# A change to a kernel

A Trainium2 kernel in raw Bass. Each change is traced through the code before it is run; then its result is given, and at the end why.

## The inputs

The reference program's inputs, by name, type and shape:

~~~text
x: float32 [6250, 256]
src: int32 [106250]
dst: int32 [106250]
edge_weight: float32 [106250]
L0_gnn_weight: float32 [256, 256]
L0_gnn_bias: float32 [256]
L1_gnn_W: float32 [256, 256]
L1_gnn_b: float32 [256]
L1_gnn_mag_w: float32 [1, 256]
L1_gnn_mag_b: float32 [1]
L1_gnn_attn_w: float32 [1, 512]
L2_gnn_W: float32 [256, 256]
L2_gnn_a: float32 [1, 512]
L3_gnn_w_neigh: float32 [256, 256]
L3_gnn_w_self: float32 [256, 256]
L3_gnn_b_self: float32 [256]
~~~

## The kernel

This version passes the check below. Parts that the changes do not touch are left out, as marked.

~~~python
from contextlib import ExitStack
import concourse.bass as bass
from concourse import mybir
P = 128
F32 = mybir.dt.float32
BF16 = mybir.dt.bfloat16
I32 = mybir.dt.int32
ALU = mybir.AluOpType
ACT = mybir.ActivationFunctionType
AX = mybir.AxisListType
N, D, E = 6250, 256, 106250
NB = -(-N // P)
TAIL = N - (NB - 1) * P
ET = -(-E // P)
EC = -(-ET // P)
W = D + 3
# ... lines 17 to 19 left out
S_REAL = ET + NB - 1
ITERS = -(-S_REAL // RING)
S = ITERS * RING
# ... lines 23 to 29 left out
ACC_BANKS = 4
SLOTS = 40
GR = 20
NG = S // GR
TURNS = S // SLOTS
BATCH = 5
HOTS = 10
CMP = 10
SUBS = GR // BATCH
OWN = 4
# ... lines 40 to 42 left out
KEEP = 8
LAST = 64
# ... lines 45 to 50 left out
def gnn_program(nc, x, src, dst, edge_weight, w0, bias0, w1, b1, mag_w, mag_b, attn_w, w2, a2,
                w_neigh, w_self, b_self, out):
    with ExitStack() as ctx:
# ... lines 54 to 56 left out
        def sem(name):
            if name not in sems:
                sems[name] = ctx.enter_context(nc.semaphore(name))
            return sems[name]
        X = sb("X", [P, NB, D])
        H = sb("H", [P, NB, W])
        A = sb("A", [P, NB, W])
        G = sb("G", [P, RING, W])
        onehot = sb("onehot", [P, RING, P])
        plain = sb("plain", [P, RING, P], BF16)
        src_tab = sb("src_tab", [P, S + RING], I32)
        dst_tab = sb("dst_tab", [P, S])
# ... lines 69 to 74 stand in the diff
        ix = sb("ix", [P, 2 * RING], I32)
        iota_node = sb("iota_node", [P, P])
        iota_part = sb("iota_part", [P, 1])
        ident = sb("ident", [P, P])
        wT = {n: sb(n, [P, 2, D]) for n in ("w0T", "w1T", "w2T", "wnT", "wsT")}
        zero_col = sb("zero_col", [P, 1])
        wide_rows = sb("wide_rows", [P, 4, D])
# ... lines 82 to 84 left out
        u_parts = wide["bb"].bitcast(BF16)
        vT = onehot[:, :, :].rearrange("p k e -> p (k e)")[:, 0:UN * D].rearrange("p (k d) -> p k d", k=UN)
        junk = G[:, 0:UN, 0:D]
# ... lines 88 to 91 left out
        cols = sb("cols", [P, 36, NB])
# ... lines 93 to 95 left out
        x_flat = X[:, :, :].rearrange("p b d -> p (b d)")
        g2 = x_flat[:, 0:RING * W].rearrange("p (k w) -> p k w", k=RING)
        o = RING * W
        oht = x_flat[:, o:o + RING * P].rearrange("p (k e) -> p k e", k=RING)
        o += RING * P
        plain2 = x_flat[:, o:o + RING * P // 2].bitcast(BF16).rearrange("p (k e) -> p k e", k=RING)
        o += RING * P // 2
        junk0 = x_flat[:, o:o + 2 * D].rearrange("p (k d) -> p k d", k=2)
        o += 2 * D
        assert o <= NB * D
# ... lines 106 to 108 left out
        table = nc.dram_tensor("table", [NB * P, W], F32, kind="Internal").ap()
        rows_dram = nc.dram_tensor("rows_dram", [S, P], BF16, kind="Internal").ap()
# ... lines 111 to 116 stand in the diff
        turned = [psum[:, k % 4, 0:D] for k in range(UN)]
        product = [psum[:, 4 + k % 4, 0:D] for k in range(UN)]
        ncol = {}
        def col(name):
            if name not in ncol:
                ncol[name] = len(ncol)
                assert len(ncol) <= 36
            return cols[:, ncol[name], :]
        def colb(name, b):
            c = col(name)
            return c[:, bass.ds(b, 1)]
# ... lines 128 to 137 stand in the diff
        equal = g_flat[:, RSW // 2:RSW // 2 + GR * P // 2].bitcast(BF16).rearrange("p (k e) -> p k e", k=GR)
        assert RSW % 2 == 0 and RSW // 2 + GR * P // 2 <= RING * W
# ... lines 140 to 142 left out
        dst_rows = plain_flat[:, 0:2 * BATCH * P].rearrange("p (m k e) -> p m k e", m=2, k=BATCH)
        hot_t = spare[:, 0:BATCH * P].bitcast(BF16).rearrange("p (m k e) -> p m k e", m=2, k=BATCH)
# ... lines 145 to 148 left out
        assert 2 * CW <= RING * P and CW // 2 <= 5 * P
# ... lines 150 to 162 left out
        same_g = e_flat[:, 10 * GR + 6:10 * GR + 8]
# ... lines 164 to 168 left out
        iota_s = a_flat[:, EC * S:EC * S + S]
# ... lines 170 to 183 left out
        for name in ("dst", "src"):
            rows_i[name] = h_flat[:, o:o + EC * P].bitcast(I32).rearrange("p (c e) -> p c e", c=EC)
# ... lines 186 to 191 left out
        tno_i = h_flat[:, o:o + EC].bitcast(I32)
        tno = h_flat[:, o + 8:o + 8 + EC]
        prev_i = h_flat[:, o + 16:o + 16 + EC].bitcast(I32)
        prev_b = h_flat[:, o + 24:o + 24 + EC].bitcast(I32)
        last_b = h_flat[:, o + 32:o + 32 + EC].bitcast(I32)
        t_start = h_flat[:, o + 40:o + 40 + EC]
        t_end = h_flat[:, o + 48:o + 48 + EC]
        iota_i = h_flat[:, o + 64:o + 64 + S].bitcast(I32)
        o += 64 + S
        wraw = h_flat[:, o:o + 4 * 2 * D].rearrange("p (n c d) -> p n c d", n=4, c=2)
        o += 8 * D
        row_a, row_b = h_flat[0:1, o:o + S + 1], h_flat[0:1, o + S + 1:o + 2 * S + 2]
        assert o + 2 * S + 2 <= NB * W and EC * S + S <= NB * W
        FULL = (ET - 1) // P
        WHOLE = ET - 1 - FULL * P
        REST = E - (ET - 1) * P
# ... lines 208 to 213 stand in the diff
                for k in range(UN):
# ... lines 215 to 218 left out
        class Chain:
            def __init__(self, eng, name):
                self.eng, self.sem, self.n, self.turn, self.each = eng, sem(name), 0, None, 0
            def __call__(self, ins):
                ins.then_inc(self.sem, 1)
                self.n += 1
                self.eng.wait_ge(self.sem, self.n if self.turn is None else self.turn * self.each + self.n)
            def loop_begin(self, i, each):
                self.turn, self.each, self.first = i, each, self.n
# ... lines 228 to 239 stand in the diff
        def batch_in(eng, q, i, j, ahead=0):
            eng.wait_ge(sem(f"batch_in{j}"), i * (16 * BATCH) + 16 * BATCH * (q * TURNS + 1 + ahead))
        def blk(t, b, lo=0, hi=D):
            return t[:, bass.ds(b, 1), lo:hi].rearrange("p b d -> p (b d)")
        @block.sync
        def _(sp):
# ... lines 246 to 254 left out
            with nc.allow_non_contiguous_dma(reason="one number of each tile"):
# ... lines 256 to 264 left out
            sp.dma_start(wide["bb"], bias0.rearrange("(p d) -> p d", p=1).to_broadcast([P, D])).then_inc(sem("weights_in"), 16)
            for name, row in (("mag", mag_w), ("at_s", attn_w[:, 0:D]), ("at_t", attn_w[:, D:2 * D])):
                sp.dma_start(wide[name], row.to_broadcast([P, D])).then_inc(sem("vectors_in"), 16)
            sp.dma_start(mag_b_col[:, :], mag_b.rearrange("(p d) -> p d", p=1).to_broadcast([P, 1])).then_inc(sem("weights_in"), 16)
            sp.wait_ge(sem("x_padded"), 1)
            sp.dma_start(X[:, 0:NB - 1, :], x[0:(NB - 1) * P, :].rearrange("(b p) d -> p b d", p=P)).then_inc(sem("x_in"), 16)
            sp.dma_start(X[0:TAIL, NB - 1, :], x[(NB - 1) * P:N, :]).then_inc(sem("x_in"), 16)
# ... lines 272 to 274 left out
            def steps_of(first):
                return nc.values_load_multi_w_load_instructions(
                    b_tab[0:1, bass.ds(first, RING)], engines=(mybir.EngineType.SP,), min_val=0, max_val=LAST + NB - 1)[1]
            def store_sum0(i, v, k):
                out_ = sums_dram[bass.ds(block_of(sp, v), 1)]
                sp.wait_ge(sem("added"), i * RING + (ACC_BANKS + k + 1))
                sp.sem_inc(sem("sp_go"), 1)
                sp.dma_start(out_.rearrange("o p w -> (o p) w"), running[:, k % KEEP, :],
                             cond=v >> 6).then_inc(sem(f"stored{k % KEEP}"), 16)
            def store_sums0():
                with sp.Fori(0, ITERS) as i:
                    vs = steps_of(i * RING)
                    for k in range(RING):
# ... lines 288 to 315 stand in the diff
                sp.dma_start(rows_dram[c * P:c * P + n, :], rows_out[0:n, c, :]).then_inc(sem("steps_out"), 16)
                sp.dma_start(cuts_dram[c * P:c * P + n, :], cuts_out[0:n, c, 0:P + 1]).then_inc(sem("steps_out"), 16)
# ... lines 318 to 323 stand in the diff
                sp.dma_start(running[:, KEEP - 1, D:W], x[0:P, 0:W - D]).then_inc(sem("running_full"), 16)
            store_sums0()
            sp.wait_ge(sem("steps_out"), 16 * (2 * EC + 2))
            sums_back(0)
            sp.wait_ge(sem("x_padded"), 2)
# ... lines 329 to 334 stand in the diff
                    sp.dma_start(row, links_dram[n:n + 1, :]).then_inc(sem("links_in"), 16)
# ... lines 336 to 351 stand in the diff
            sp.wait_ge(sem("out_stored"), 32)
        @block.gpsimd
        def _(pool):
# ... lines 355 to 360 left out
            def gather_group(i, each, shift, slots, ix0):
                for k in range(RING):
                    if k % HALF == 0:
                        pool.wait_ge(sem("ix_ready"), i * (each // HALF) + ((shift + k) // HALF + 1))
                    pool.wait_ge(sem("slot_used"), i * each + (shift + k + 1))
                    pool.sem_inc(sem("pool_go"), 1)
                    pool.indirect_dma_start(slots[:, k, :], None, table,
# ... lines 368 to 373 stand in the diff
                    pool.indirect_dma_start(ring[:, s % SLOTS, :], None, table,
                                            bass.IndirectOffsetOnAxis(src_tab[:, s:s + 1], 0)
                                            ).then_inc(sem(f"batch_in{s // BATCH % (SLOTS // BATCH)}"), 16)
            def gathers_layer0():
                with pool.Fori(0, ITERS // 2) as i:
# ... lines 379 to 381 left out
            def stage(n, source):
                pool.wait_ge(sem("v_ready"), n + 1)
                with pool.Fori(0, OUTER) as i:
                    for k in range(UN):
                        pool.wait_ge(sem("turned_kept"), i * UN + (n * NB + k + 1))
                        pool.sem_inc(sem("pool_go"), 1)
                        pool.tensor_copy(staged[:, k, :], blk(source, i * UN + k)).then_inc(sem("staged"), 1)
            pool.wait_ge(sem("table_stored"), 16)
            gathers_layer0()
            stage(0, A)
# ... lines 392 to 405 left out
        def _(pe):
            pe.sem_inc(sem("slot_used"), 2 * RING)
            pe.sem_inc(sem("used"), SLOTS)
# ... lines 409 to 434 left out
            def transform(n, weight, bias=None):
                def turn(b, k, j):
                    pe.wait_ge(sem("staged"), j + 1)
                    pe.wait_ge(sem("turned_kept"), j + (UN - 2))
                    for c in range(2):
                        ins = pe.transpose(turned[k][:, c * P:c * P + P], staged[:, k, c * P:c * P + P], ident[:, :])
                    ins.then_inc(sem("turned"), 1)
# ... lines 442 to 456 left out
            def sum_step0(i, each, shift, slots, k):
                pe.wait_ge(sem("hot"), i * each + (shift + k + 1 + 2 * RING))
                pe.wait_ge(sem("added"), i * each + (shift + k + 1))
# ... lines 460 to 462 left out
            def sum_step(q, i, k):
                if q < 2:
                    pe.wait_ge(sem("hot_w"), i * SLOTS + (q * S + GR + k + 1))
                elif k % BATCH == 0:
                    pe.wait_ge(sem("hot_1"), i * (SLOTS // BATCH) + (k // BATCH + 1))
                    batch_in(pe, q, i, k // BATCH)
                pe.wait_ge(sem("sum_added"), i * SLOTS + (q * S + k + 1))
                pe.matmul(psum[:, k % ACC_BANKS, 0:W], hots[:, k % HOTS, :], ring[:, k, :],
                          start=True, stop=True).then_inc(sem("used"), 1)
# ... lines 472 to 478 left out
            def own_blocks(first):
                vs = nc.values_load_multi_w_load_instructions(
                    b_tab[0:1, bass.ds(first, RING)], engines=(mybir.EngineType.PE,), min_val=0, max_val=LAST + NB - 1)[1]
                return [block_of(pe, v) for v in vs]
            def own_row(i, shift, bs, k):
# ... lines 484 to 486 left out
                pe.matmul(psum[:, 4 + k % 2, 0:D + 1], oht[:, k, :], blk(H, bs[k], 0, D + 1),
                          start=True, stop=True).then_inc(sem("own_row"), 1)
            def sums_layer0():
# ... lines 490 to 493 left out
                with pe.Fori(0, ITERS // 2) as i:
# ... lines 495 to 499 left out
                            sum_step0(i, 2 * RING, g * RING, g_of[g], k)
# ... lines 501 to 516 stand in the diff
                pe.transpose(psum[0:GR, 4, 0:P], cand, ident[:, :]).then_inc(sem("scores_t"), 1)
            def turn_ends(n):
                pe.wait_ge(sem("ends"), n)
                pe.sem_inc(sem("pe_go"), 1)
                pe.transpose(psum[0:1, 5, 0:GR], run_max[:, P - 1:P], ident[0:GR, 0:GR])
                pe.transpose(psum[0:1, 5, GR:2 * GR], back_max[:, 0:1], ident[0:GR, 0:GR]).then_inc(sem("ends_t"), 1)
# ... lines 523 to 527 left out
            def turn_maxima(n):
                pe.wait_ge(sem("maxima"), n)
                pe.sem_inc(sem("pe_go"), 1)
                pe.transpose(psum[:, 7, 0:GR], run_max, ident[0:GR, 0:GR]).then_inc(sem("maxima_t"), 1)
# ... lines 532 to 535 left out
            def softmax_sums():
# ... lines 537 to 545 left out
                def turn(i, last):
                    for h in range(2):
                        on = not (last and h)
                        n = i * 2 + (h + 2)
                        for k in range(GR):
                            sum_step(0, i, h * GR + k)
                            if on and k == 8:
                                turn_scores(n)
                            if on and k == 10:
                                turn_ends(n)
                            if on and k == 12:
                                turn_links(n)
                            if on and k == 14:
# ... lines 559 to 568 stand in the diff
                    own_batch(1, 0, 0, m, m)
                def turn(i, last):
                    for h in range(2):
                        for k in range(GR):
                            sum_step(1, i, h * GR + k)
# ... lines 574 to 585 stand in the diff
            transform(0, wT["w0T"])
            if LAYERS > 1:
# ... lines 588 to 597 left out
        def _(act):
            chain = Chain(act, "act_step")
            def func(out_, in_, f, **kw):
                kw.setdefault("bias", zero_col[:, 0:1])
                return act.activation(out_, in_, f, **kw)
# ... lines 603 to 606 left out
            def keep_turned(n):
                with act.Fori(0, OUTER) as i:
# ... lines 609 to 612 left out
            def indices(i, each, shift, half, ix0=0):
                act.wait_ge(sem("slot_used"), i * each + (shift + half * HALF + HALF))
                act.copy(ix[:, ix0 + half * HALF:ix0 + half * HALF + HALF],
                         src_tab[:, bass.ds(i * each + (shift + half * HALF), HALF)]).then_inc(sem("ix_ready"), 1)
            def weigh0(i, each, shift, k, par=0):
                act.wait_ge(sem("slot_used"), i * each + (shift + k + 1 + RING))
# ... lines 619 to 626 left out
            def weigh(q, i, t):
                if t % CMP == 0:
                    act.wait_ge(sem("equal_in"), i * (SLOTS // CMP) + (q * (S // CMP) + t // CMP + 1))
                act.wait_ge(sem("used"), i * SLOTS + (SLOTS + q * S + t + 1 - HOTS))
                func(hots[:, t % HOTS, :], equal[:, t % GR, :], ACT.Identity,
                     scale=cg[t // GR][:, t % GR:t % GR + 1]).then_inc(sem("hot_w"), 1)
            def dst_rows_in(i, first):
                act.wait_ge(sem("hot_t"), i * (2 * SUBS) + (first + 1))
                act.sem_inc(sem("act_go"), 1)
                m = first % 2
                act.dma_start(dst_rows[:, m, :, :],
                              rows_dram[bass.ds(i * SLOTS + first * BATCH, BATCH), :].rearrange("(o k) e -> o k e", o=1)
                              .to_broadcast([P, BATCH, P])).then_inc(sem(f"dst_rows{m}"), 16)
            def weighted(q):
                if q == 1:
                    act.wait_ge(sem("table_stored"), 48)
                    for first in range(SUBS):
                        dst_rows_in(0, first)
                group_coefs(q, 0, 0)
                def turn(i, last):
                    for h in range(2):
                        for k in range(GR):
                            if q == 1 and k in (0, 3, 7, 11) and not (last and h):
                                dst_rows_in(i, SUBS + h * SUBS + (0, 3, 7, 11).index(k))
# ... lines 651 to 660 stand in the diff
            def relu_norm(n):
                act.wait_ge(sem("rstd_ready"), n + 1)
                with act.Fori(0, OUTER) as i:
                    for k in range(UN):
                        b = i * UN + k
                        ins = func(blk(H, b), blk(X, b), ACT.Relu, bias=colb("nmr", b), scale=colb("rstd", b))
                    ins.then_inc(sem("h_ready"), 1)
                chain.eng.wait_ge(sem("h_ready"), OUTER * (n + 1))
            def square_sums(source, name, go, n, done):
                act.wait_ge(sem(go), n)
                with act.Fori(0, OUTER) as i:
                    for k in range(UN):
# ... lines 673 to 675 left out
                        ins = func(vT[:, k, :], blk(source, b), ACT.Square, accum_out=colb(name, b))
# ... lines 677 to 719 left out
            def node_func(n, out_, in_, f, **kw):
                act.wait_ge(sem("arg_ready"), n)
                func(out_, in_, f, **kw).then_inc(sem("value_ready"), 1)
# ... lines 723 to 778 left out
        def _(dve):
            chain = Chain(dve, "vec_step")
            ts, tt, stt = dve.tensor_scalar, dve.tensor_tensor, dve.scalar_tensor_tensor
# ... lines 782 to 794 left out
            dve.sem_inc(sem("added"), ACC_BANKS)
            dve.sem_inc(sem("hot"), 2 * RING)
            dve.sem_inc(sem("own_used"), 2)
            dve.sem_inc(sem("sum_added"), ACC_BANKS)
# ... lines 799 to 818 left out
            for c in range(EC):
                ins = ts(pick[:, c, :], iota_s, t_start[:, c:c + 1], None, ALU.is_ge)
            chain(ins)
            for c in range(EC):
                ins = stt(pick[:, c, :], iota_s, t_end[:, c:c + 1], pick[:, c, :], ALU.is_le, ALU.mult)
# ... lines 824 to 829 left out
            for h in range(2):
# ... lines 831 to 835 left out
                chain(tt(iota_s[:, a:z], iota_s[:, a:z], psum[:, 6 + h, 0:SH], ALU.subtract))
                chain(stt(dst_tab[:, a:z], iota_s[:, a:z], -float(P), psum[:, h, 0:SH], ALU.mult, ALU.add))
                chain(tt(own_out[:, a:z], own_out[:, a:z], psum[:, h, 0:SH], ALU.is_equal))
# ... lines 839 to 844 stand in the diff
            dve.sem_inc(sem("tables_kept"), 1)
            chain(ts(own_out, own_out, -1.0, BIG, ALU.add, ALU.mult))
            dve.wait_ge(sem("dst_turned"), 1)
            for c in range(EC):
# ... lines 849 to 874 left out
            def layernorm(n):
                sweep(dve, chain, lambda b, k: dve.bn_stats(out=blk(stats, b, 0, 6), in_=blk(X, b)))
# ... lines 877 to 881 left out
                chain(stt(col("t2"), col("t2"), 0.25, col("t2"), ALU.mult, ALU.mult))
                chain(stt(mv[:, :, 1], col("t1"), 1.0 / D, col("t2"), ALU.mult, ALU.add))
# ... lines 884 to 886 left out
                stt(col("nmr"), mv[:, :, 0], -1.0, col("rstd"), ALU.mult, ALU.mult).then_inc(sem("rstd_ready"), 1)
                dve.wait_ge(sem("h_ready"), OUTER * (n + 1))
            def compare(out_, first, n):
                return tt(out_, iota_node[:, :].rearrange("p (o n) -> p o n", o=1).to_broadcast([P, n, P]),
                          dst_tab[:, bass.ds(first, n)].rearrange("p (s o) -> p s o", o=1).to_broadcast([P, n, P]),
                          ALU.is_equal)
            def add_sum0(i, each, shift, k):
                dve.wait_ge(sem("slot_used"), i * each + (2 * RING + shift + k + 1))
                dve.wait_ge(sem(f"stored{k % KEEP}"), i * (each // KEEP * 16) + ((shift + k) // KEEP * 16 + 16))
# ... lines 896 to 909 stand in the diff
            def ring_in(q, i, h):
                for j in range(SUBS):
                    batch_in(dve, q, i, h % 2 * SUBS + j, h // 2)
            def guard(out_, in_, least=MIN_NORM ** 2):
                chain(ts(out_, in_, least, None, ALU.max))
# ... lines 915 to 925 left out
            def rows(source, k_scale, b):
                return ts(blk(source, b), blk(source, b), colb(k_scale, b), None, ALU.mult)
            dve.wait_ge(sem("x_in"), 32)
            layernorm(0)
            dve.wait_ge(sem("x2_ready"), 1)
            dve.memset(H[:, :, AUX2:W], 0.0)
# ... lines 932 to 973 left out
            dve.wait_ge(sem(f"stored{KEEP - 1}"), 16)
# ... lines 975 to 989 left out
            dve.wait_ge(sem("sums_back"), 16)
# ... lines 991 to 1100 left out
            dve.wait_ge(sem("x_in"), 64)
            sweep(dve, chain, lambda b, k: stt(blk(X, b), blk(A, b), colb("t1", b), blk(X, b), ALU.mult, ALU.add))
            def best_scores(i, h):
                ring_in(0, i, h)
                at = ring[:, h % 2 * GR:h % 2 * GR + GR, :]
                chain(tt(tg, at[:, :, AUX3], not_own[:, bass.ds(i * SLOTS + h * GR, GR)], ALU.add))
                tt(cand, tg, at[:, :, AUX2], ALU.max).then_inc(sem("scores"), 1)
# ... lines 1108 to 1113 left out
            def row_links(i, h):
# ... lines 1115 to 1122 left out
                tt(link_out, back_row[:, 1:GR + 1], no_link[:, bass.ds(s0 + 1, GR)], ALU.add).then_inc(sem("links"), 1)
# ... lines 1124 to 1126 left out
            def group_maxima(i, h):
                dve.wait_ge(sem("links_t"), i * 2 + (h + 1))
                chain(dve.tensor_copy(links, psum[0:GR, 6, 0:2]))
                chain(dve.tensor_tensor_scan(back_max, cut[:, 0:P], psum[0:GR, 4, 0:P], links[:, 0:1], ALU.add, ALU.max))
                dve.tensor_tensor_scan(run_max[:, ::-1], cut[:, 1:P + 1][:, ::-1], back_max[:, ::-1], links[:, 1:2],
                                       ALU.add, ALU.max).then_inc(sem("maxima"), 1)
            def softmax_exponents(i, h):
                dve.wait_ge(sem("maxima_t"), i * 2 + (h + 1))
                dve.wait_ge(sem("coef_ready"), i * 2 + (h + 1))
                tt(zg[h % 2], ring[:, h % 2 * GR:h % 2 * GR + GR, AUX2], psum[:, 7, 0:GR],
                   ALU.subtract).then_inc(sem("z_ready"), 1)
            def fade_first(i, h):
                dve.wait_ge(sem("fade_t"), i * 2 + (h + 1))
                chain(stt(fade_1, psum[:, 7, P:P + 1], -1.0, is_first[:, bass.ds(i * 2 + h, 1)], ALU.add, ALU.mult))
                chain(ts(same_g[:, h:h + 1], fade_1, 1.0, same_tab[:, bass.ds(i * SLOTS + h * GR, 1)], ALU.add, ALU.mult))
            def softmax_sums():
                dve.wait_ge(sem("links_in"), 16 * 5)
                equals(0, 0, 0)
                equals(0, 0, CMP)
                best_scores(0, 0)
                row_maxima(0, 0)
                row_links(0, 0)
                group_maxima(0, 0)
# ... lines 1150 to 1158 stand in the diff
                                equals(0, i, (h + 1) * GR)
                            if k == 6:
                                best_scores(i, h + 1)
                            if k == 8:
                                row_maxima(i, h + 1)
                            if k == 10:
                                row_links(i, h + 1)
                            if k == 12:
                                group_maxima(i, h + 1)
                            if k == 14:
# ... lines 1169 to 1184 stand in the diff
                chain(dve.tensor_copy(col("t0"), col("u")))
# ... lines 1186 to 1189 left out
                dve.sem_inc(sem("u_parts"), 1)
            def turned_hots(i, first):
                dve.wait_ge(sem(f"dst_rows{first % 2}"), i * (16 * SUBS) + 16 * (first // 2 + 1))
                dve.wait_ge(sem("own_done"), i * (2 * SUBS) + (first + 1))
                ts(hot_t[:, first % 2, :, :].rearrange("p k e -> p (k e)"),
                   dst_rows[:, first % 2, :, :].rearrange("p k e -> p (k e)"), iota_part[:, 0:1], None,
                   ALU.is_equal).then_inc(sem("hot_t"), 1)
            def leaky_exponents(i, h):
                ring_in(1, i, h)
                dve.wait_ge(sem("own_done"), i * (2 * SUBS) + (2 + SUBS * (h + 1)))
                dve.tensor_reduce(tg, psum[:, 4 + h % 2, 0:GR * OWN].rearrange("p (k c) -> p k c", c=OWN)[:, :, 0:3], AX.X,
                                  ALU.add).then_inc(sem("own_taken"), 1)
                dve.wait_ge(sem("own_taken"), i * 2 + (h + 3))
                chain(tt(tg, tg, ring[:, h % 2 * GR:h % 2 * GR + GR, AUX2], ALU.add))
                chain(ts(cand, tg, -0.2, None, ALU.mult))
                dve.wait_ge(sem("coef_ready"), i * 2 + (NG + h + 1))
                stt(zg[h % 2], tg, -1.0, cand, ALU.mult, ALU.min).then_inc(sem("z_ready"), 1)
            def scored_sums():
                for first in range(SUBS):
                    turned_hots(0, first)
                equals(1, 0, 0)
                equals(1, 0, CMP)
# ... lines 1212 to 1219 stand in the diff
                                turned_hots(i, SUBS + h * SUBS + k // 4)
                            if k == 2:
                                equals(1, i, (h + 1) * GR)
                            if k == 15:
# ... lines 1224 to 1238 stand in the diff
                    compare(hots[:, j % 2 * BATCH:j % 2 * BATCH + BATCH, :], i * SLOTS + j * BATCH,
                            BATCH).then_inc(sem("hot_1"), 1)
# ... lines 1241 to 1254 stand in the diff
                dve.sem_inc(sem("v_ready"), 1)
                scalar_func(chain.eng.tensor_copy(col("t0"), col("mag")))
                keep_products(1, lambda b, k: dve.tensor_copy(blk(H, b), product[k]))
# ... lines 1258 to 1261 left out
                chain(stt(col("t1"), col("mag"), 1.5, col("t1"), ALU.mult, ALU.mult))
# ... lines 1263 to 1271 left out
                chain(dve.memset(back_row[:, GR:GR + 1], -BIG))
# ... lines 1273 to 1278 stand in the diff
                sweep(dve, chain, lambda b, k: stt(blk(A, b), blk(A, b), colb("t0", b), blk(H, b), ALU.mult, ALU.add))
# ... lines 1280 to 1289 left out
                chain(ts(col("t4"), col("t4"), 0.95, -1.0, ALU.mult, ALU.add))
# ... lines 1291 to 1298 stand in the diff
                dve.wait_ge(sem("vectors_in"), 16 * 5)
# ... lines 1300 to 1302 left out
                dve.memset(H[:, :, AUX], 1.0)
# ... lines 1304 to 1319 stand in the diff
                dve.wait_ge(sem("table_stored"), 64)
# ... lines 1321 to 1332 stand in the diff
        "L1_gnn_mag_b", "L1_gnn_attn_w", "L2_gnn_W", "L2_gnn_a", "L3_gnn_w_neigh", "L3_gnn_w_self", "L3_gnn_b_self"]
def kernel(**inputs):
# ... lines 1335 to 1339 left out
    for name in _INS:
        a = _np.ascontiguousarray(inputs[name])
        arrays[f"in_{name}"] = a
        args.append(nc.dram_tensor(f"in_{name}", a.shape, mybir.dt.from_np(a.dtype), kind="ExternalInput").ap())
    args.append(nc.dram_tensor("out_0", (N, D), F32, kind="ExternalOutput").ap())
    gnn_program(nc, *args)
    return _run(nc, [arrays], core_ids=[0]).results[0]["out_0"]
~~~

## The check

Each version is built for the chip and then run in the instruction-level simulator with its race detector on. The run must end, and the outputs must be finite and agree with the reference within bounds. A version can fail by a data race, a semaphore race, a deadlock, NaN or inf, wrong values, a read of memory that it has not written, or a refusal by the build. The simulator fills memory that was never written with NaN and refuses most reads of bytes that still belong to an earlier tile.

## Change 1, to the kernel above

~~~diff
--- before.py
+++ after.py
@@ -69,6 +69,7 @@
         w_tab = sb("w_tab", [P, S])
         misc = sb("misc", [P, S])
         b_tab = misc[0:1, 0:S].bitcast(I32)
+        block_tab = misc[64:65, 0:S].bitcast(I32)
         same_tab = sb("same_tab", [P, S])
         bias_row = {"b1": misc[32:33, 0:D], "bs": misc[32:33, D:2 * D]}
         ones_row = misc[32:33, 2 * D:2 * D + P]
@@ -111,6 +112,7 @@
         cuts_dram = nc.dram_tensor("cuts_dram", [S, P + 1], BF16, kind="Internal").ap()
         links_dram = nc.dram_tensor("links_dram", [3, CW], BF16, kind="Internal").ap()
         own_dram = nc.dram_tensor("own_dram", [P, S], F32, kind="Internal").ap()
+        x_dram = nc.dram_tensor("x_dram", [NB * P, D], F32, kind="Internal").ap()
         sums_dram = nc.dram_tensor("sums_dram", [NB, P, W], F32, kind="Internal").ap()
         psum = ctx.enter_context(nc.psum_tensor("psum", [P, 8, 512], F32))
         hot_bank = [psum[:, 6 + h, :].bitcast(BF16).rearrange("p (k e) -> p k e", k=HALF) for h in range(2)]
@@ -128,10 +130,10 @@
         a_flat = A[:, :, :].rearrange("p b w -> p (b w)")
         h_flat = H[:, :, :].rearrange("p b w -> p (b w)")
         running = a_flat[:, 0:KEEP * W].rearrange("p (k w) -> p k w", k=KEEP)
-        ring = a_flat[:, KEEP * W:(KEEP + SLOTS) * W].rearrange("p (k w) -> p k w", k=SLOTS)
-        run_max = a_flat[0:GR, (KEEP + SLOTS) * W:(KEEP + SLOTS) * W + P]
-        back_max = a_flat[0:GR, (KEEP + SLOTS) * W + P:(KEEP + SLOTS) * W + 2 * P]
-        assert (KEEP + SLOTS) * W + 2 * P <= NB * W
+        ring = x_flat[:, 0:SLOTS * W].rearrange("p (k w) -> p k w", k=SLOTS)
+        run_max = x_flat[0:GR, SLOTS * W:SLOTS * W + P]
+        back_max = x_flat[0:GR, SLOTS * W + P:SLOTS * W + 2 * P]
+        assert SLOTS * W + 2 * P <= NB * D
         g_flat = G[:, :, :].rearrange("p k w -> p (k w)")
         RSW = NG * (P + 1)
         cuts = g_flat[0:GR, 0:RSW // 2].bitcast(BF16).rearrange("p (g e) -> p g e", g=NG)
@@ -208,6 +210,10 @@
         def block_of(eng, v):
             return nc.s_assert_within(eng.snap(v & (LAST - 1)), 0, NB - 1,
                                       skip_runtime_bounds_check_because="set-up clamps the steps' blocks to NB - 1")
+        def blocks_at(engine, first, n):
+            return nc.values_load_multi_w_load_instructions(
+                block_tab[0:1, bass.ds(first, n)], engines=(engine,), min_val=0, max_val=NB - 1,
+                skip_runtime_bounds_check_because="set-up clamps the steps' blocks to NB - 1")[1]
         block = ctx.enter_context(nc.Block())
         def sweep(eng, chain, step, then=None):
             with eng.Fori(0, OUTER) as i:
@@ -228,12 +234,6 @@
             def loop_end(self, turns):
                 assert self.n - self.first == self.each, self.n - self.first
                 self.n = self.first + turns * self.each
-                self.turn = None
-            def last_turn(self, i, turns):
-                self.turn, self.first = i, self.n - turns * self.each
-                self.n = self.first
-            def last_end(self, turns):
-                self.n += turns * self.each
                 self.turn = None
         def landed(eng, i, shift, k):
             eng.wait_ge(sem(f"gathered{k + shift % (2 * RING)}"), i * 16 + 16 * (shift // (2 * RING) + 1))
@@ -288,28 +288,8 @@
                         store_sum0(i, vs[k], k)
                 for j in range(KEEP):
                     sp.wait_ge(sem(f"stored{j}"), 16 + 16 * S // KEEP)
-            def store_sum(q, i, v, k):
-                out_ = sums_dram[bass.ds(block_of(sp, v), 1)]
-                sp.wait_ge(sem("sum_added"), i * SLOTS + (q * S + ACC_BANKS + k + 1))
-                sp.sem_inc(sem("sp_go"), 1)
-                sp.dma_start(out_.rearrange("o p w -> (o p) w"), running[:, k % KEEP, :],
-                             cond=v >> 6).then_inc(sem(f"kept{k % KEEP}"), 16)
-            def store_sums(q):
-                def turn(i):
-                    for k0 in range(0, SLOTS, CMP):
-                        vs = nc.values_load_multi_w_load_instructions(
-                            b_tab[0:1, bass.ds(i * SLOTS + k0, CMP)], engines=(mybir.EngineType.SP,),
-                            min_val=0, max_val=LAST + NB - 1)[1]
-                        for k in range(k0, k0 + CMP):
-                            store_sum(q, i, vs[k - k0], k)
-                with sp.Fori(0, TURNS) as i:
-                    turn(i)
-                for j in range(KEEP):
-                    sp.wait_ge(sem(f"kept{j}"), 16 + 16 * (q + 1) * S // KEEP)
             def sums_back(n):
                 sp.dma_start(A[:, :, :], sums_dram.rearrange("b p w -> p b w")).then_inc(sem("sums_back"), 16)
-            for j in range(KEEP):
-                sp.sem_inc(sem(f"kept{j}"), 16)
             sp.wait_ge(sem("rows_kept"), 1)
             for c in range(EC):
                 n = min(P, S - c * P)
@@ -318,6 +298,12 @@
             sp.dma_start(own_dram, own_out).then_inc(sem("steps_out"), 16)
             sp.dma_start(links_dram.rearrange("(o n) s -> o n s", o=1), links_out).then_inc(sem("steps_out"), 16)
             store_table(0)
+            def keep_x(q):
+                sp.wait_ge(sem("x_ready"), q + 1)
+                sp.dma_start(x_dram.rearrange("(b p) d -> p b d", p=P), X[:, :, :]).then_inc(sem("x_kept"), 16)
+            def x_back(q):
+                sp.wait_ge(sem("used"), SLOTS + (q + 1) * S)
+                sp.dma_start(X[:, :, :], x_dram.rearrange("(b p) d -> p b d", p=P)).then_inc(sem("x_in"), 16)
             for j in range(KEEP):
                 sp.dma_start(running[:, j, 0:D], x[0:P, :]).then_inc(sem(f"stored{j}"), 16)
             with nc.allow_non_contiguous_dma(reason="three columns"):
@@ -329,6 +315,7 @@
             sp.dma_start(X[:, 0:NB - 1, :], x[0:(NB - 1) * P, :].rearrange("(b p) d -> p b d", p=P)).then_inc(sem("x_in"), 16)
             sp.dma_start(X[0:TAIL, NB - 1, :], x[(NB - 1) * P:N, :]).then_inc(sem("x_in"), 16)
             if LAYERS > 1:
+                keep_x(0)
                 store_table(1)
                 sp.dma_start(cuts, cuts_dram.rearrange("(g r) e -> r g e", r=GR)).then_inc(sem("links_in"), 16)
                 for n, row in enumerate((no_link, no_pass, no_back)):
@@ -336,16 +323,15 @@
                 sp.dma_start(not_own, own_dram).then_inc(sem("links_in"), 16)
                 for name, row in (("a_src", a2[:, 0:D]), ("a_dst", a2[:, D:2 * D])):
                     sp.dma_start(wide[name], row.to_broadcast([P, D])).then_inc(sem("vectors_in"), 16)
-                store_sums(0)
-                sums_back(1)
+                x_back(0)
             if LAYERS > 2:
+                keep_x(1)
                 store_table(2)
-                store_sums(1)
-                sums_back(2)
+                x_back(1)
             if LAYERS > 3:
+                keep_x(2)
                 store_table(3)
-                store_sums(2)
-                sums_back(3)
+                x_back(2)
             sp.wait_ge(sem("x_final"), 1)
             sp.dma_start(out[0:(NB - 1) * P, :].rearrange("(b p) d -> p b d", p=P), X[:, 0:NB - 1, :]).then_inc(sem("out_stored"), 16)
             sp.dma_start(out[(NB - 1) * P:N, :], X[0:TAIL, NB - 1, :]).then_inc(sem("out_stored"), 16)
@@ -368,6 +354,7 @@
                                             bass.IndirectOffsetOnAxis(ix[:, ix0 + k:ix0 + k + 1], 0)
                                             ).then_inc(sem(f"gathered{k + ix0}"), 16)
             def gathers(q):
+                pool.wait_ge(sem("x_kept"), 16 * (q + 1))
                 for s in range(S):
                     if s % BATCH == 0:
                         pool.wait_ge(sem("used"), q * S + s + BATCH)
@@ -501,16 +488,14 @@
                 for k in range(RING):
                     sum_step0(0, 2 * RING, S - RING, G, k)
             def own_batch(q, i, h, m, first):
-                vs = nc.values_load_multi_w_load_instructions(
-                    b_tab[0:1, bass.ds(i * SLOTS + first * BATCH, BATCH)], engines=(mybir.EngineType.PE,),
-                    min_val=0, max_val=LAST + NB - 1)[1]
+                vs = blocks_at(mybir.EngineType.PE, i * SLOTS + first * BATCH, BATCH)
                 if m == 0:
                     pe.wait_ge(sem("own_taken"), i * 2 + (first // SUBS + 1))
                 pe.wait_ge(sem("hot_t"), i * (2 * SUBS) + (first + 3))
                 for k in range(BATCH):
                     c = m * BATCH + k
                     ins = pe.matmul(psum[:, 4 + h, c * OWN:c * OWN + P], hot_t[:, first % 2, k, :],
-                                    u_parts[:, bass.ds(block_of(pe, vs[k]) * OWN, P)], start=True, stop=True)
+                                    u_parts[:, bass.ds(vs[k] * OWN, P)], start=True, stop=True)
                 ins.then_inc(sem("own_done"), 1)
             def turn_scores(n):
                 pe.wait_ge(sem("scores"), n)
@@ -559,10 +544,8 @@
                                 turn_maxima(n)
                         if on:
                             spread_fade(n)
-                with pe.Fori(0, TURNS - 1) as i:
-                    turn(i, False)
-                with pe.Fori(TURNS - 1, TURNS) as i:
-                    turn(i, True)
+                for i in range(TURNS):
+                    turn(i, i == TURNS - 1)
             def scored_sums():
                 pe.wait_ge(sem("u_parts"), 1)
                 for m in range(SUBS):
@@ -574,12 +557,10 @@
                             if not (last and h) and k in (4, 8, 12, 15):
                                 m = (4, 8, 12, 15).index(k)
                                 own_batch(1, i, 1 - h, m, SUBS + h * SUBS + m)
-                with pe.Fori(0, TURNS - 1) as i:
-                    turn(i, False)
-                with pe.Fori(TURNS - 1, TURNS) as i:
-                    turn(i, True)
+                for i in range(TURNS):
+                    turn(i, i == TURNS - 1)
             def plain_sums():
-                with pe.Fori(0, TURNS) as i:
+                for i in range(TURNS):
                     for k in range(SLOTS):
                         sum_step(2, i, k)
             sums_layer0()
@@ -651,10 +632,8 @@
                             weigh(q, i, h * GR + k)
                         if not (last and h):
                             group_coefs(q, i, h + 1)
-                with act.Fori(0, TURNS - 1) as i:
-                    turn(i, False)
-                with act.Fori(TURNS - 1, TURNS) as i:
-                    turn(i, True)
+                for i in range(TURNS):
+                    turn(i, i == TURNS - 1)
             def rstd(n):
                 act.wait_ge(sem("var_ready"), n + 1)
                 func(col("std"), mv[:, :, 1], ACT.Sqrt, bias=tiny[:, 0:1]).then_inc(sem("std_ready"), 1)
@@ -839,6 +818,7 @@
             dve.memset(same_tab[:, 0:1], 0.0)
             chain(tt(same_tab[:, 1:S], iota_s[:, 1:S], iota_s[:, 0:S - 1], ALU.is_equal))
             chain(ts(iota_s[0:1, :], iota_s[0:1, :], float(NB - 1), None, ALU.min))
+            dve.tensor_copy(block_tab, iota_s[0:1, :])
             chain(ts(b_tab[:, S - 1:S], iota_s[0:1, S - 1:S], 0.0, None, ALU.add))
             chain(ts(iota_s[0:1, :], iota_s[0:1, :], float(LAST), None, ALU.add))
             chain(stt(b_tab[:, 0:S - 1], same_tab[0:1, 1:S], -float(LAST), iota_s[0:1, 0:S - 1], ALU.mult, ALU.add))
@@ -896,14 +876,13 @@
                 dve.wait_ge(sem("added"), i * each + (ACC_BANKS + shift + k))
                 stt(running[:, k % KEEP, :], running[:, (k - 1) % KEEP, :], same_tab[:, bass.ds(i * each + (shift + k), 1)],
                     psum[:, k % ACC_BANKS, 0:W], ALU.mult, ALU.add).then_inc(sem("added"), 1)
-            def add_sum(q, i, t, same=None):
+            def add_sum(q, i, t, at, same=None):
+                dve.wait_ge(sem("sum_added"), i * SLOTS + (ACC_BANKS + q * S + t))
                 dve.wait_ge(sem("used"), i * SLOTS + (SLOTS + q * S + t + 1))
-                dve.wait_ge(sem(f"kept{t % KEEP}"), i * (SLOTS // KEEP * 16) + ((q * S + t) // KEEP * 16 + 16))
-                dve.wait_ge(sem("sum_added"), i * SLOTS + (ACC_BANKS + q * S + t))
                 if same is None:
                     same = same_tab[:, bass.ds(i * SLOTS + t, 1)]
-                stt(running[:, t % KEEP, :], running[:, (t - 1) % KEEP, :], same,
-                    psum[:, t % ACC_BANKS, 0:W], ALU.mult, ALU.add).then_inc(sem("sum_added"), 1)
+                total = blk(A, at, 0, W)
+                stt(total, total, same, psum[:, t % ACC_BANKS, 0:W], ALU.mult, ALU.add).then_inc(sem("sum_added"), 1)
             def equals(q, i, t):
                 dve.wait_ge(sem("hot_w"), i * SLOTS + (q * S + t + CMP))
                 compare(equal[:, t % GR:t % GR + CMP, :], i * SLOTS + t, CMP).then_inc(sem("equal_in"), 1)
@@ -1150,9 +1129,10 @@
                 softmax_exponents(0, 0)
                 def turn(i, last):
                     for h in range(2):
+                        at = blocks_at(mybir.EngineType.DVE, i * SLOTS + h * GR, GR)
                         fade_first(i, h)
                         for k in range(GR):
-                            add_sum(0, i, h * GR + k, same_g[:, h:h + 1] if k == 0 else None)
+                            add_sum(0, i, h * GR + k, at[k], same_g[:, h:h + 1] if k == 0 else None)
                             if last and h:
                                 continue
                             if k == 3:
@@ -1169,16 +1149,8 @@
                                 softmax_exponents(i, h + 1)
                             if k == 17:
                                 equals(0, i, (h + 1) * GR + CMP)
-                EACH = 2 * (2 + 1 + 1 + 3 + 2)
-                with dve.Fori(0, TURNS - 1) as i:
-                    chain.loop_begin(i, EACH)
-                    turn(i, False)
-                    chain.loop_end(TURNS - 1)
-                with dve.Fori(TURNS - 1, TURNS) as i:
-                    chain.last_turn(i, TURNS - 1)
-                    turn(i, True)
-                    chain.last_end(TURNS - 1)
-                dve.wait_ge(sem("sums_back"), 32)
+                for i in range(TURNS):
+                    turn(i, i == TURNS - 1)
             def split_u():
                 dve.memset(u_parts, 0.0)
                 parts = u_parts.rearrange("p (b c) -> p c b", c=OWN)[:, :, 0:NB]
@@ -1212,8 +1184,9 @@
                 leaky_exponents(0, 0)
                 def turn(i, last):
                     for h in range(2):
+                        at = blocks_at(mybir.EngineType.DVE, i * SLOTS + h * GR, GR)
                         for k in range(GR):
-                            add_sum(1, i, h * GR + k)
+                            add_sum(1, i, h * GR + k, at[k])
                             if last and h:
                                 continue
                             if k in (0, 4, 8, 12):
@@ -1224,15 +1197,8 @@
                                 leaky_exponents(i, h + 1)
                             if k == 17:
                                 equals(1, i, (h + 1) * GR + CMP)
-                with dve.Fori(0, TURNS - 1) as i:
-                    chain.loop_begin(i, 4)
-                    turn(i, False)
-                    chain.loop_end(TURNS - 1)
-                with dve.Fori(TURNS - 1, TURNS) as i:
-                    chain.last_turn(i, TURNS - 1)
-                    turn(i, True)
-                    chain.last_end(TURNS - 1)
-                dve.wait_ge(sem("sums_back"), 48)
+                for i in range(TURNS):
+                    turn(i, i == TURNS - 1)
             def plain_sums():
                 def ones(i, j):
                     dve.wait_ge(sem("used"), i * SLOTS + (SLOTS + 2 * S + (j - 1) * BATCH))
@@ -1241,14 +1207,15 @@
                 ones(0, 0)
                 def turn(i, last):
                     for t in range(SLOTS):
+                        if t % GR == 0:
+                            at = blocks_at(mybir.EngineType.DVE, i * SLOTS + t, GR)
                         if t % BATCH == 0 and not (last and t == SLOTS - BATCH):
                             ones(i, t // BATCH + 1)
-                        add_sum(2, i, t)
-                with dve.Fori(0, TURNS - 1) as i:
-                    turn(i, False)
-                with dve.Fori(TURNS - 1, TURNS) as i:
-                    turn(i, True)
+                        add_sum(2, i, t, at[t % GR])
+                for i in range(TURNS):
+                    turn(i, i == TURNS - 1)
             if LAYERS > 1:
+                dve.sem_inc(sem("x_ready"), 1)
                 layernorm(1)
                 dve.wait_ge(sem("vectors_in"), 16 * 3)
                 dots(H, lambda b: wide["mag"], "mag")
@@ -1273,6 +1240,7 @@
                 dve.wait_ge(sem("first_dst"), 1)
                 chain(ts(is_first, psum[:, 7, 2 * P:2 * P + NG], iota_part[:, 0:1], None, ALU.is_equal))
                 softmax_sums()
+                dve.wait_ge(sem("sum_added"), ACC_BANKS + S)
             if LAYERS > 1:
                 chain(ts(col("t0"), A[:, :, AUX], 1e-10, None, ALU.add))
                 chain(dve.reciprocal(col("t0"), col("t0")))
@@ -1291,8 +1259,10 @@
                 chain(tt(col("t4"), col("t4"), col("t3"), ALU.mult))
                 chain(ts(col("t4"), col("t4"), 1.0, None, ALU.add))
                 chain(tt(col("t1"), col("t1"), col("t4"), ALU.mult))
+                dve.wait_ge(sem("x_in"), 80)
                 sweep(dve, chain, lambda b, k: stt(blk(X, b), blk(A, b), colb("t1", b), blk(X, b), ALU.mult, ALU.add))
             if LAYERS > 2:
+                dve.sem_inc(sem("x_ready"), 1)
                 layernorm(2)
                 dve.sem_inc(sem("v_ready"), 1)
                 keep_products(2, lambda b, k: dve.tensor_copy(blk(H, b), product[k]))
@@ -1304,16 +1274,19 @@
                 chain(dve.tensor_copy(H[:, :, AUX2], col("st")))
                 dve.sem_inc(sem("rows_ready"), 1)
                 scored_sums()
+                dve.wait_ge(sem("sum_added"), ACC_BANKS + 2 * S)
                 chain(ts(tiny[:, 7:8], iota_part[:, :], float(TAIL), None, ALU.is_ge))
                 chain(tt(A[:, NB - 1, AUX:AUX + 1], A[:, NB - 1, AUX:AUX + 1], tiny[:, 7:8], ALU.add))
                 chain(dve.reciprocal(col("t0"), A[:, :, AUX]))
                 sweep(dve, chain, lambda b, k: rows(A, "t0", b))
                 sweep(dve, chain, lambda b, k: ts(blk(H, b), blk(A, b), 0.0, None, ALU.min))
                 dve.sem_inc(sem("elu_min"), 1)
+                dve.wait_ge(sem("x_in"), 96)
                 sweep(dve, chain, lambda b, k: stt(blk(X, b), blk(A, b), 0.0, blk(X, b), ALU.max, ALU.add))
                 dve.wait_ge(sem("elu_exp"), OUTER)
                 sweep(dve, chain, lambda b, k: stt(blk(X, b), blk(H, b), -1.0, blk(X, b), ALU.add, ALU.add))
             if LAYERS > 3:
+                dve.sem_inc(sem("x_ready"), 1)
                 layernorm(3)
                 chain(dve.memset(H[:, :, AUX:W], 1.0))
                 dve.sem_inc(sem("rows_ready"), 1)
@@ -1321,12 +1294,13 @@
                 dve.sem_inc(sem("v_ready"), 1)
                 keep_products(3, lambda b, k: dve.tensor_copy(blk(H, b), product[k]))
                 plain_sums()
-                dve.wait_ge(sem("sums_back"), 64)
+                dve.wait_ge(sem("sum_added"), ACC_BANKS + 3 * S)
                 chain(ts(col("t0"), A[:, :, AUX], 1.0, None, ALU.max))
                 chain(dve.reciprocal(col("t0"), col("t0")))
                 sweep(dve, chain, lambda b, k: rows(A, "t0", b))
                 dve.sem_inc(sem("v_ready"), 1)
                 keep_products(4, lambda b, k: tt(blk(H, b), blk(H, b), product[k], ALU.add))
+                dve.wait_ge(sem("x_in"), 112)
                 sweep(dve, chain, lambda b, k: tt(blk(X, b), blk(X, b), blk(H, b), ALU.add))
             dve.sem_inc(sem("x_final"), 1)
 _INS = ["x", "src", "dst", "edge_weight", "L0_gnn_weight", "L0_gnn_bias", "L1_gnn_W", "L1_gnn_b", "L1_gnn_mag_w",
~~~

### Trace

1. Hunks in order.
 - `block_tab`: row 64 of `misc`, int32. `x_dram`: a DRAM copy of X.
 - `ring`, `run_max`, `back_max`: moved from A to `x_flat`.
 - `blocks_at`: loads block numbers. Chain loses `last_turn`/`last_end`.
 - SP: `store_sum(s)` and semaphores `kept*` go; `keep_x`, `x_back`, `x_ready` and `x_kept` come in; `sums_back(1..3)` go.
 - Pool: `gathers` waits on `x_kept`.
 - PE, ACT, DVE: the turn loops become Python loops; `own_batch` uses `blocks_at`.
 - DVE set-up: `tensor_copy(block_tab, ...)` after the clamp.
 - `add_sum`: accumulates in place in `blk(A, at, 0, W)`.
 - Layers: new `sum_added` waits, and `x_in` waits of 80, 96 and 112.

2. Space. `SLOTS * W + 2 * P` = 40·259 + 256 = 10616, against NB·D = 49·256 = 12544, so the assert holds. `misc` already exists with 128 partitions. SBUF does not grow.

3. Is X saved before the ring overwrites it? `x_ready` is raised before each of layernorm(1), (2) and (3), following a sweep over X. `keep_x(q)` waits for q+1, and `gathers(q)` waits `x_kept` ≥ 16(q+1), which is the full count of each DMA. The table itself is built from H, which relu_norm makes from X, and layernorm waits for `h_ready`. The lines that join `gathers` to `table_stored` are partly left out. Nothing printed leaves a gather ahead of the save.

4. Is the restore ordered? `x_back(0)` waits `used` ≥ 40 + S. `used` starts at 40 and rises by one per ring matmul, so all S matmuls have finished. The last DVE ring reads feed the coefficients of those matmuls, and the `run_max` transpose precedes them on PE. `x_in` counts 32 after the padded load and 64 after the reload, then 80, 96, 112; these agree with the waits before each write of X. This closes.

5. Does `block_tab` exist before it is read? The tensor_copy follows the chained clamp and carries no increment, but later chained instructions on the same engine complete after it. The Trainium skill's PSUM page calls VectorE's queue strict FIFO. The next write of `iota_s` also follows a chained `ts(b_tab...)`. The row holds integers from 0 to 48, so `at` stays in A and `vs[k] * OWN` stays in `u_parts`.

6. Does the in-place add order its own reads? For step t, `sum_added` ≥ 4 + qS + t means that steps 0..t−1 are complete, so the read of `total` sees the preceding write. PE waits `sum_added` ≥ qS + k + 1 before reusing bank k%4, the same distance as before. The removed `kept` waits guarded only stores from `running`, which are gone. `t0` reads A after `sum_added` ≥ 4 + S. No race appears here.

7. Is A finite at first use? `sums_back(0)` filled all of A for layer 0, and a first step of a block multiplies by `same` = 0. The remaining question is whether every `same` = 0 falls on the first step of its own block, since `total` is now chosen by the clamped number while `same_tab` is computed earlier.

8. Numbers. ET = ceil(106250/128) = 831, NB = 49, S_REAL = 831 + 48 = 879. S is a multiple of RING, and the loops need it divisible by 40, so S is at least 880. Step 879 at least is padding. RING's value is left out, but 879 is not a multiple of 40.

9. What does `same_tab` hold at the first padding step? The order is: `chain(tt(same_tab[:, 1:S], iota_s[:, 1:S], iota_s[:, 0:S - 1], ALU.is_equal))`, then the clamp to `float(NB - 1)`. The earlier code settles the unclamped value. It stored step s only when `b_tab` had bit 6, which is block + 64 − 64·same[s+1], and `b_tab[:, S - 1:S]` gets `+ 0.0`, so the last step is never stored. Had padding carried block 48, the last run would have had `same` = 1 up to the end and block 48 would never have been written to `sums_dram`. That version passes, so padding starts with `same` = 0 and an unclamped number other than 48, which the clamp turns to 48. The old code then dropped that padding run.

10. Replay on the new code. Middle trip: a step inside block 20 has `same` = 1 and adds to A[20]. Step 878 or earlier completes A[48]. The first padding step then has `same` = 0, `at` = 48, so `stt(total, total, same, psum...)` computes 0·A[48] + psum. The finished sum of block 48 is discarded. Nothing restores it, and no condition such as `cond=v >> 6` remains.

11. What is psum there? `dst_tab` is the picked destination minus 128 × the unclamped block number. With a block above 48, real destinations give a negative number, and an unpicked step gives a negative one too, so no real edge matches `iota_node`. The one-hot is zero and so is the product. A[48] becomes 0 in all W columns for nodes 6144..6249, AUX included.

12. Consequence by layer. Layer 1: `ts(col("t0"), A[:, :, AUX], 1e-10, None, ALU.add)` keeps the reciprocal finite, so block 48 is merely wrong. Layer 2: `tiny[:, 7:8]` adds 1 only for partitions ≥ TAIL = 106. For partitions 0..105, `chain(dve.reciprocal(col("t0"), A[:, :, AUX]))` takes 1/0 = inf, and `rows(A, "t0", b)` multiplies 0 by inf, which is NaN. The later ELU sweeps take A[48] through min and max with 0.0 on the way to X[48].

13. Remaining places. With the Python loops `turn` is None and Chain counts straight on; `i*2` and `i*SLOTS` waits become constants. PE and ACT counts are unchanged, so no wait is short.

14. Weighing. The ordering of X, ring and A closes. The clamped padding step overwriting block 48 happens on every schedule; it first makes finite errors in layer 1, then a division by zero in layer 2 without a guard. The forecast is inf and NaN reaching the output, with plain wrong values as the alternative should the ELU's max and min swallow the NaN.

Verdict before the run: it produces NaN or inf (chance of passing: 5 in 100).

### Result

The version produced NaN or inf.

~~~text
NonfiniteError: cols has 106 nonfinite elements, 82.8125%
~~~

## Trying a fix

Steps 10 to 12 found this. The 106 nonfinite elements of `cols` are partitions 0 to TAIL − 1, and 106 of 128 is 82.8125%: layer 2's reciprocal of the zeroed `A[:, 48, AUX]`. Padding steps must preserve the finished total; `add_sum` serves all three layers.

~~~diff
--- before.py
+++ after.py
@@ -882,4 +882,6 @@
                 if same is None:
                     same = same_tab[:, bass.ds(i * SLOTS + t, 1)]
+                if i * SLOTS + t >= S_REAL:
+                    same = 1.0
                 total = blk(A, at, 0, W)
                 stt(total, total, same, psum[:, t % ACC_BANKS, 0:W], ALU.mult, ALU.add).then_inc(sem("sum_added"), 1)
~~~

From `S_REAL` on, the total is multiplied by 1.0 and gains a zero product, so block 48 survives. Layer 0 keeps `same_tab` and its store bits; semaphore counts and space are unchanged. All callers now pass a Python integer for `i`. The risks are a left-out step numbering that starts padding before `S_REAL`, which its name makes unlikely, and a fault in layer 3 that the early stop hid. Chance of passing: 84 in 100.

The patched version passed the check.

The run confirms that padding wiped block 48's totals; the patched version was not run on a chip. The patch cures the fault: it adds no wait and gives up no part of the change. That padding starts at `S_REAL` rests on left-out numbering, which the pass bears out for these inputs. The flags in `same_tab` may be another place to mend, but only once `b_tab` has used them; left-out lines may read them too.

## Why change 1 failed

The rule comes from the code's arithmetic: a zero product leaves an in-place total alone only if the total is kept, so a padding step whose clamped number names a finished block must either carry a keep factor of 1, go to a spare target or not be added at all. Before the change, `running` took the restart and `cond=v >> 6` left the last run unstored, so block 48's stored sum survived. A chip would lose that block's sums too.

The trace in hindsight. The forecast was right, by the true cause. Steps 9 and 10 decided it: the unclamped comparison and the clamped address meet at the first padding step. Step 11's claim that unpicked steps give no matching destination rested on left-out set-up lines; the failing run bears out that the padding product was zero in AUX on the partitions counted. Step 14's alternative, that max and min might swallow the NaN, was not reached, since the run stopped at `cols`; nor was NaN in the output, and the message does not show layer 1's finite errors. The patched version passes with the order of the X save and restore as the trace found it, which settles that order for the simulator only.

To carry over. When accumulation moves from a buffer with conditional stores to in-place sums addressed by a clamped index, replay the padding steps: check that the restart flag and the clamped address name the same run.
